# A change to a kernel

A Trainium2 kernel in Tile for eight cores. Each change is traced through the code before it is run; then its result is given, and at the end why.

## The inputs

From the reference program:

~~~python
kernel_name = 'mk_adj_resnorm_d4_adj_r2_b1cbf4'
~~~

The reference program's inputs, by name, type and shape, before any split over the cores:

~~~text
x: bfloat16 [8, 1024, 128]
adj: bfloat16 [1024, 1024]
L0_gnn_W: bfloat16 [128, 128]
L0_gnn_b_lin: bfloat16 [128]
L0_gnn_b: bfloat16 [128]
L1_gnn_W1: bfloat16 [256, 128]
L1_gnn_b1: bfloat16 [256]
L1_gnn_g1: bfloat16 [256]
L1_gnn_be1: bfloat16 [256]
L1_gnn_W2: bfloat16 [128, 256]
L1_gnn_b2: bfloat16 [128]
L1_gnn_g2: bfloat16 [128]
L1_gnn_be2: bfloat16 [128]
L2_gnn_W: bfloat16 [3, 128, 128]
L2_gnn_bias: bfloat16 [128]
L3_gnn_W: bfloat16 [128, 128]
L3_gnn_a: bfloat16 [256, 1]
~~~

## The kernel

This version passes the check below.

~~~python
from contextlib import ExitStack
from concourse import bass, mybir
from concourse.libnrt import PhysicalAddress, logical_to_physical_core_id
from concourse.replica_groups import get_dma_mask_from_physical
F32 = mybir.dt.float32
BF16 = mybir.dt.bfloat16
ACT = mybir.ActivationFunctionType
ALU = mybir.AluOpType
AX = mybir.AxisListType
N_CORES = 8
GROUPS = [list(range(N_CORES))]
NB = 8
S_BOUND = 60.0
def input_shard_spec():
    return {"x": (("core_a", "core_b", "hbm"), None, None)}
def _row(ap):
    return ap.rearrange("(o p) -> o p", o=1)
def kernel(tc, ins, outs):
    nc = tc.nc
    out = outs[0]
    V, S, T, G = nc.vector, nc.scalar, nc.tensor, nc.gpsimd
    with ExitStack() as es:
        sb = es.enter_context(tc.sbuf_pool(name="sb", bufs=1))
        wk = es.enter_context(tc.sbuf_pool(name="wk", bufs=3))
        ps = es.enter_context(tc.tile_pool(name="ps", bufs=1, space=bass.MemoryType.PSUM))
        def rsq(dst, var):
            S.activation(dst, var, ACT.Ln, bias=epsc[:])
            S.activation(dst, dst, ACT.Exp, scale=-0.5)
        def sbt(name, shape, dt=BF16):
            return sb.tile(shape, dt, name=name)
        def bank(name, b, shape, dt=F32):
            return ps.tile(shape, dt, name=name, offset=b * 2048)
        adjT = sbt("adjT", [128, NB, NB, 128])
        drec = sbt("drec", [128, NB, 129], F32)
        rec1 = sbt("rec1", [128, NB, 2, 3], F32)
        rec2 = sbt("rec2", [128, NB, 1, 3], F32)
        es.enter_context(tc.manual_schedule())
        S.preload_act_table_set("natural_log_exp_and_others")
        cc_scope = tc.collective(replica_groups=GROUPS, shared_outs=[adjT[:], drec[:], rec1[:], rec2[:]], sems=4)
        cc = cc_scope.__enter__()
        onesb = sbt("onesb", [128, 128])
        V.memset(onesb[:], 1.0)
        ident = sbt("ident", [128, 128])
        G.affine_select(out=ident[:], in_=onesb[:], compare_op=ALU.is_equal, fill=0.0, base=0, pattern=[[-1, 128]], channel_multiplier=1)
        epsc = sbt("epsc", [128, 1], F32)
        V.memset(epsc[:], 1e-5)
        nonesb = sbt("nonesb", [128, 128])
        V.memset(nonesb[:], -1.0)
        xs = sbt("xs", [128, NB, 128])
        for h in range(2):
            nc.sync.dma_start(out=xs[:, 4 * h:4 * h + 4], in_=ins["x"][0][512 * h:512 * h + 512, :].rearrange("(j p) c -> p j c", p=128))
        w0 = sbt("w0", [128, 128])
        nc.scalar.dma_start(out=w0[:], in_=ins["L0_gnn_W"][:, :])
        brow = sbt("brow", [1, 2, 128])
        blc = sbt("blc", [128, 1])
        nc.scalar.dma_start(out=blc[:], in_=ins["L0_gnn_b_lin"][:].rearrange("(p o) -> p o", o=1))
        adjn = sbt("adjn", [128, NB, 1024])
        adjo = sbt("adjo", [128, 1024])
        pid = nc.sync.partition_id()
        pid_g = G.partition_id()
        nc.sync.dma_start(out=adjn[:, 0, :], in_=ins["adj"][0:128, :])
        nc.sync.dma_start(out=adjo[:], in_=ins["adj"][bass.ds(pid * 128, 128), :])
        dgo = sbt("dgo", [128, 128])
        nc.sync.dma_start(out=dgo[:], in_=ins["adj"][bass.ds(pid * 128, 128), bass.ds(pid * 128, 128)])
        for q in range(1, 8):
            nc.sync.dma_start(out=adjn[:, q, :], in_=ins["adj"][q * 128:(q + 1) * 128, :])
        nc.scalar.dma_start(out=brow[:, 0, :], in_=_row(ins["L0_gnn_b_lin"][:]))
        nc.scalar.dma_start(out=brow[:, 1, :], in_=_row(ins["L0_gnn_b"][:]))
        b2col = sbt("b2col", [128, 1])
        nc.sync.dma_start(out=b2col[:], in_=ins["L2_gnn_bias"][:].rearrange("(p o) -> p o", o=1))
        w1n = sbt("w1n", [128, 2, 128])
        nc.sync.dma_start(out=w1n[:], in_=ins["L1_gnn_W1"][:, :].rearrange("(k p) d -> p k d", p=128))
        w2n = sbt("w2n", [128, 256])
        nc.sync.dma_start(out=w2n[:], in_=ins["L1_gnn_W2"][:, :])
        w3 = sbt("w3", [128, 128])
        nc.sync.dma_start(out=w3[:], in_=ins["L3_gnn_W"][:, :])
        a12 = sbt("a12", [128, 2])
        nc.sync.dma_start(out=a12[:], in_=ins["L3_gnn_a"][:, :].rearrange("(k p) o -> p (k o)", p=128))
        wl2 = sbt("wl2", [128, 3, 128])
        nc.sync.dma_start(out=wl2[:], in_=ins["L2_gnn_W"][:, :, :].rearrange("k f o -> f k o"))
        gcols = sbt("gcols", [128, 6])
        for nm, k, o in (("L1_gnn_g1", 2, 0), ("L1_gnn_be1", 2, 2), ("L1_gnn_g2", 1, 4), ("L1_gnn_be2", 1, 5)):
            nc.sync.dma_start(out=gcols[:, o:o + k], in_=ins[nm][:].rearrange("(k p) -> p k", p=128))
        cmat = sbt("cmat", [128, 128])
        G.tensor_scalar(cmat[:], ident[:], -1.0 / 128, None, ALU.add)
        identf = sbt("identf", [128, 128], F32)
        G.tensor_copy(identf[:], ident[:])
        onesf = sbt("onesf", [1, 128], F32)
        G.memset(onesf[:], 1.0)
        umask = sbt("umask", [128, 128])
        lmask = sbt("lmask", [128, 128])
        G.affine_select(out=umask[:], in_=onesb[:], compare_op=ALU.is_gt, fill=0.0, base=0, pattern=[[-1, 128]], channel_multiplier=1)
        G.affine_select(out=lmask[:], in_=onesb[:], compare_op=ALU.is_gt, fill=0.0, base=0, pattern=[[1, 128]], channel_multiplier=-1)
        st1 = sbt("st1", [128, 4, 6], F32)
        snd1 = sbt("snd1", [128, 2, 3], F32)
        snd2 = sbt("snd2", [128, 1, 3], F32)
        G.memset(snd1[:, :, 0:1], 1.0)
        G.memset(snd2[:, :, 0:1], 1.0)
        G.memset(st1[:, 3, 0:1], 512.0)
        warm = bank("warm", 7, [128, 4, 128])
        for i in range(7):
            T.matmul(warm[:], onesb[:], onesb[:].rearrange("p (a b) -> p a b", a=1).broadcast_to([128, 4, 128]), start=True, stop=True)
        xT = sbt("xT", [128, 1024])
        hT = sbt("hT", [128, 1024])
        blf = sbt("blf", [128, 1], F32)
        V.tensor_copy(blf[:], blc[:])
        ptx = []
        for h in range(2):
            pt = bank("pt_x%d" % h, (4, 0)[h], [128, 4, 128], BF16)
            ptx.append(pt)
            for j in range(4):
                T.transpose(pt[:, j, :], xs[:, 4 * h + j, :], ident[:])
            V.tensor_copy(xT[:, h * 512:(h + 1) * 512], pt[:].rearrange("p j c -> p (j c)"))
        for q in range(2):
            p = [bank("ph%d%d" % (q, i), ((6, 5), (2, 3))[q][i], [128, 256]) for i in range(2)]
            for i in range(2):
                T.matmul(p[i][:], w0[:], xT[:, q * 512 + i * 256:q * 512 + i * 256 + 256], start=True, stop=True)
            S.activation(hT[:, q * 512:q * 512 + 256], p[0][:], ACT.Identity, bias=blf[:])
            V.tensor_scalar(hT[:, q * 512 + 256:q * 512 + 512], p[1][:], blf[:], None, ALU.add)
        mb = sbt("mb", [128, NB, 1024])
        def make_mb(j, eng):
            eng.tensor_scalar(mb[:, j, :], adjn[:, j, :], 1e16, -1e16, ALU.mult, ALU.add)
        pS = {}
        def score(i):
            pS[i] = bank("pS", 2 * (i % 2), [128, 1024])
            for q in range(2):
                T.matmul(pS[i][:, q * 512:(q + 1) * 512], hT[:, i * 128:(i + 1) * 128], hT[:, q * 512:(q + 1) * 512], start=True, stop=True)
        score(0)
        pa = bank("pa", 5, [128, NB, 128], BF16)
        for i in range(NB):
            T.transpose(pa[:, i, :], adjo[:, i * 128:(i + 1) * 128], ident[:])
        adjTo = sbt("adjTo", [128, NB, 128])
        S.copy(adjTo[:], pa[:])
        score(1)
        hn = sbt("hn", [128, NB, 128])
        bsum = sbt("bsum", [1, 1, 128])
        ph2 = [bank("ph2%d" % q, 6 + q, [128, 4, 128]) for q in range(2)]
        def natural(q):
            T.matmul(ph2[q][:], onesb[0:1, :], bsum[:].broadcast_to([1, 4, 128]), start=True, stop=False)
            for j in range(4):
                T.matmul(ph2[q][:, j, :], xT[:, (4 * q + j) * 128:(4 * q + j + 1) * 128], w0[:], start=False, stop=(j == 3))
        dgm = sbt("dgm", [128, 128])
        drow = sbt("drow", [1, 128], F32)
        dsnd = sbt("dsnd", [128, 129], F32)
        dD = sbt("dD", [128, NB, 128])
        gf = sbt("gf", [128, 6], F32)
        dga = sbt("dga", [128, 2, 4, 128])
        dg = {}
        def deg_pool():
            own = bass.ds(pid_g * 128, 128)
            G.tensor_tensor(dga[:, 0], adjTo[:, 0:4, :], adjTo[:, 4:8, :], ALU.add)
            G.tensor_tensor(dga[:, 1], adjn[:, 0:4, own], adjn[:, 4:8, own], ALU.add)
        def deg_pe():
            prs = dg[0] = bank("prs", 7, [128, 128])
            T.matmul(prs[0:1, :], nonesb[:, 0:1], dgm[:], start=True, stop=False)
            for i in range(8):
                T.matmul(prs[0:1, :], onesb[:, 0:1], dga[:, i // 4, i % 4, :], start=False, stop=(i == 7))
        def deg_act():
            S.activation(drow[:], dg[0][0:1, :], ACT.Ln, bias=1.0)
            S.activation(drow[:], drow[:], ACT.Exp, scale=-0.5)
        def dinv_pe():
            pbc = dg[1] = bank("pbc", 7, [128, 129])
            T.matmul(pbc[:, 0:128], onesf[:], drow[:], start=True, stop=True)
            T.matmul(pbc[:, 128:129], drow[:], onesf[:, 0:1], start=True, stop=True)
        def dinv_send():
            S.copy(dsnd[:], dg[1][:])
            cc.remote_dma_broadcast_einops(drec[:], dsnd[:], remote_sem=cc.sems[1], repeat="R p f -> S p R f")
            cc.wait_inc(cc.sems[1], 16, acquire=[drec[:]])
        dinvc = drec[:, :, 128]
        x1b = sbt("x1b", [128, NB, 128])
        x1s = sbt("x1s", [128, NB, 128])
        zall = sbt("zall", [128, NB, 128], F32)
        mv = sbt("mv0", [128, NB, 2], F32)
        rs0 = sbt("rs0", [128, NB], F32)
        rsd = sbt("rsd", [128, NB], F32)
        pA = [None, None]
        adjd = sbt("adjd", [128, NB, 128])
        sm, nmx, pr, rsum, pT, pTs, pO = {}, {}, {}, {}, {}, {}, {}
        nmxa = sbt("nmxa", [128, NB], F32)
        rsua = sbt("rsua", [128, NB], F32)
        rina = sbt("rina", [128, NB], F32)
        nba = sbt("nba", [128, NB], F32)
        def smax(i):
            sm[i] = wk.tile([128, 1024], F32, name="sm")
            nmx[i] = nmxa[:, i:i + 1]
            V.tensor_tensor_reduce(out=sm[i][:], in0=pS[i][:], in1=mb[:, i, :], scale=-1.0, scalar=3e38, op0=ALU.add, op1=ALU.min, accum_out=nmx[i])
        def expo(i):
            pr[i] = wk.tile([128, 1024], BF16, name="pr")
            rsum[i] = rsua[:, i:i + 1]
            S.activation(pr[i][:], sm[i][:], ACT.Exp, bias=nmx[i], scale=-1.0, accum_out=rsum[i])
        def trans(i):
            pT[i] = bank("pT", {1: 6, 3: 6, 5: 6, 7: 2}.get(i, 4), [128, NB, 128], BF16)
            for m in range(NB):
                T.transpose(pT[i][:, m, :], pr[i][:, m * 128:(m + 1) * 128], ident[:])
        def evac(i):
            pTs[i] = wk.tile([128, NB, 128], BF16, name="pTs")
            if i == 6:
                S.copy(pTs[i][:], pT[i][:])
            elif i in (1, 7):
                V.tensor_copy(pTs[i][:, 0:4], pT[i][:, 0:4])
                S.copy(pTs[i][:, 4:8], pT[i][:, 4:8])
            else:
                V.tensor_copy(pTs[i][:], pT[i][:])
        def pv(i):
            pO[i] = bank("pO", {2: 0, 3: 1, 4: 7, 5: 3, 7: 0}.get(i, 5), [128, 128])[:]
            for m in range(NB):
                T.matmul(pO[i], pTs[i][:, m, :], hn[:, m, :], start=(m == 0), stop=(m == NB - 1))
        rinv, stt = {}, {}
        def recip(i, n=1):
            for k in range(i, i + n):
                rinv[k] = rina[:, k:k + 1]
            V.reciprocal(rina[:, i:i + n], rsua[:, i:i + n])
        def resid(i):
            V.scalar_tensor_tensor(zall[:, i, :], pO[i], rinv[i], xs[:, i, :], ALU.mult, ALU.add)
        def stats(i):
            stt[i] = wk.tile([128, 6], F32, name="st")
            V.bn_stats(stt[i][:], zall[:, i, :])
        def aggr(i):
            V.bn_aggr(mv[:, i, :], stt[i][:])
        def norm(a, b):
            rsq(rs0[:, a:b], mv[:, a:b, 1])
        def scaled(a, b, eng):
            eng.tensor_tensor(rsd[:, a:b], rs0[:, a:b], dinvc[:, a:b], ALU.mult)
            for j in range(a, b):
                eng.tensor_scalar(x1s[:, j, :], zall[:, j, :], mv[:, j, 0:1], rsd[:, j:j + 1], ALU.subtract, ALU.mult)
        def plain(a, b, eng):
            for j in range(a, b):
                eng.tensor_scalar(x1b[:, j, :], zall[:, j, :], mv[:, j, 0:1], rs0[:, j:j + 1], ALU.subtract, ALU.mult)
        def agg(j, q):
            own = 4 * q <= j < 4 * q + 4
            if j == 0:
                pA[q] = bank("pA%d" % q, 6 + q, [128, 512])
            if own:
                lo = j - 4 * q
                ops = [(0, lo, adjT[:, 4 * q:j, j, :]), (lo, lo + 1, adjd[:, j, :]), (lo + 1, 4, adjT[:, j + 1:4 * q + 4, j, :])]
            else:
                ops = [(0, 4, adjT[:, 4 * q:4 * q + 4, j, :])]
            ops = [o for o in ops if o[1] > o[0]]
            for n_, (a, b, rhs) in enumerate(ops):
                T.matmul(pA[q][:, a * 128:b * 128], x1s[:, j, :], rhs, start=(j == 0 and n_ == 0), stop=(j == NB - 1 and n_ == len(ops) - 1), skip_group_check=True)
        make_mb(0, G)
        G.tensor_tensor(bsum[:], brow[:, 0:1, :], brow[:, 1:2, :], ALU.add)
        make_mb(1, G)
        make_mb(2, G)
        G.tensor_tensor(dgm[:], dgo[:], ident[:], ALU.mult)
        cc.remote_dma_broadcast_einops(adjT[:].rearrange("p r m n -> p r (m n)"), adjTo[:].rearrange("p m n -> p (m n)"), remote_sem=cc.sems[0], repeat="R p f -> S p R f")
        for j in range(3, 6):
            make_mb(j, G)
        deg_pool()
        make_mb(6, G)
        make_mb(7, G)
        def keep_warm(b, n):
            w = bank("warm", b, [128, 4, 128])
            for i in range(n):
                T.matmul(w[:], onesb[:], onesb[:].rearrange("p (a b) -> p a b", a=1).broadcast_to([128, 4, 128]), start=True, stop=True)
        wT = sbt("wT", [128, NB, 128])
        w1T, w2T, w3T, wl2T = wT[:, 0:2, :], wT[:, 2:4, :], wT[:, 4, :], wT[:, 5:8, :]
        ng = sbt("ng", [128, 2], F32)
        smax(0)
        expo(0)
        smax(1)
        natural(0)
        score(2)
        natural(1)
        expo(1)
        for q in range(2):
            S.copy(hn[:, 4 * q:4 * q + 4, :], ph2[q][:])
        def x1sc(j, eng):
            if eng is S:
                S.activation(x1s[:, j, :], zall[:, j, :], ACT.Identity, bias=nba[:, j:j + 1], scale=rsd[:, j:j + 1])
            else:
                eng.tensor_scalar(x1s[:, j, :], zall[:, j, :], mv[:, j, 0:1], rsd[:, j:j + 1], ALU.subtract, ALU.mult)
        def scale2(a, eng):
            eng.tensor_tensor(rsd[:, a:a + 2], rs0[:, a:a + 2], dinvc[:, a:a + 2], ALU.mult)
        def negb(a, b):
            V.scalar_tensor_tensor(nba[:, a:b], mv[:, a:b, 0], -1.0, rsd[:, a:b], ALU.mult, ALU.mult)
        trans(0)
        score(3)
        smax(2)
        evac(0)
        recip(0)
        score(4)
        trans(1)
        pv(0)
        smax(3)
        expo(2)
        evac(1)
        recip(1)
        score(5)
        trans(2)
        resid(0)
        smax(4)
        expo(3)
        evac(2)
        score(6)
        pv(1)
        trans(3)
        smax(5)
        expo(4)
        deg_pe()
        smax(6)
        expo(5)
        score(7)
        evac(3)
        deg_act()
        trans(4)
        dinv_pe()
        pv(2)
        trans(5)
        pv(3)
        smax(7)
        expo(6)
        cc.wait_inc(cc.sems[0], 16, acquire=[adjT[:]])
        for j in range(NB):
            G.tensor_tensor(adjd[:, j, :], adjT[:, j, j, :], ident[:], ALU.add)
        dinv_send()
        expo(7)
        evac(4)
        stats(0)
        resid(1)
        trans(6)
        pv(4)
        stats(1)
        aggr(0)
        aggr(1)
        norm(0, 2)
        evac(5)
        recip(2, 3)
        evac(6)
        trans(7)
        pv(5)
        scaled(0, 2, G)
        resid(2)
        resid(3)
        evac(7)
        pv(6)
        pv(7)
        stats(2)
        stats(3)
        aggr(2)
        aggr(3)
        norm(2, 4)
        resid(4)
        recip(5, 3)
        resid(5)
        agg(0, 0)
        agg(0, 1)
        scale2(2, G)
        x1sc(2, G)
        stats(4)
        stats(5)
        negb(3, 4)
        x1sc(3, S)
        aggr(4)
        aggr(5)
        norm(4, 6)
        resid(6)
        resid(7)
        stats(6)
        stats(7)
        scale2(4, V)
        aggr(6)
        aggr(7)
        norm(6, 8)
        x1sc(4, V)
        x1sc(5, V)
        pwt = [bank("pwt", 1, [128, 2, 128], BF16)]
        for k in range(2):
            T.transpose(pwt[0][:, k, :], w1n[:, k, :], ident[:])
        scale2(6, V)
        x1sc(6, V)
        x1sc(7, V)
        S.copy(wT[:, 0:2, :], pwt[0][:, 0:2, :])
        G.tensor_copy(gf[:], gcols[:])
        G.tensor_scalar(ng[:], gf[:, 0:2], -1.0, None, ALU.mult)
        for j, q in ((1, 0), (1, 1), (2, 0), (2, 1), (3, 0), (3, 1), (4, 0), (4, 1), (5, 0), (6, 0), (7, 0), (5, 1), (6, 1), (7, 1)):
            agg(j, q)
        plain(0, 8, G)
        ag = sbt("ag", [128, 1024])
        for q in range(2):
            V.tensor_tensor(ag[:, q * 512:(q + 1) * 512].rearrange("p (r n) -> p r n", r=4), pA[q][:].rearrange("p (r n) -> p r n", r=4), drec[:, 4 * q:4 * q + 4, 0:128], ALU.mult)
        pH = [[bank("pH%d%d" % (k, q), 2 * q + k, [128, 512]) for q in range(2)] for k in range(2)]
        for q in range(2):
            for k in (1, 0):
                T.matmul(pH[k][q][:], wT[:, k, :], ag[:, q * 512:(q + 1) * 512], start=True, stop=True)
        keep_warm(6, 4)
        junk = sbt("junk", [128, 512])
        asum = sbt("asum", [128, 3], F32)
        def act_stats(dst, src):
            S.activation(junk[:], src, ACT.Identity, accum_out=asum[:, 0:1])
            S.activation(junk[:], src, ACT.Square, accum_out=asum[:, 1:2])
            S.activation(dst[:, 1:2], asum[:, 0:1], ACT.Copy, scale=1.0 / 512)
            S.activation(asum[:, 2:3], asum[:, 0:1], ACT.Square, scale=512.0 ** -0.5)
            S.activation(dst[:, 2:3], asum[:, 2:3], ACT.Identity, bias=asum[:, 1:2], scale=-1.0)
        V.bn_stats(st1[:, 0, :], pH[0][0][:])
        V.bn_stats(st1[:, 2, :], pH[1][1][:])
        V.bn_stats(st1[:, 1, :], pH[0][1][:])
        act_stats(st1[:, 3, :], pH[1][0][:])
        V.bn_aggr(snd1[:, 1, 1:3], st1[:, 2:4, :].rearrange("p a b -> p (a b)")[:, 0:9])
        V.bn_aggr(snd1[:, 0, 1:3], st1[:, 0:2, :].rearrange("p a b -> p (a b)"))
        pwt2 = bank("pwt2", 4, [128, 6, 128], BF16)
        def bn_send(snd, rec, sem):
            cc.remote_dma_broadcast_einops(rec[:].rearrange("p r k t -> p r (k t)"), snd[:].rearrange("p k t -> p (k t)"), remote_sem=sem, repeat="R p f -> S p R f")
            cc.wait_inc(sem, 16, acquire=[rec[:]])
        wa1r = sbt("wa1r", [128, 128])
        wa2 = sbt("wa2", [128, 2])
        wcc = sbt("wcc", [128, 4, 128])
        wl2c, w3c = wcc[:, 0:3, :], wcc[:, 3, :]
        b2c = sbt("b2c", [128, 1], F32)
        dbc = sbt("dbc", [128, 1024])
        bnd = sbt("bnd", [1, 3], F32)
        flag = sbt("flag", [1, 1], mybir.dt.int32)
        dU = sbt("dU", [128, NB, 128])
        dL = sbt("dL", [128, NB, 128])
        def fill1():
            for k, src in enumerate((w2n[:, 0:128], w2n[:, 128:256], w3[:], wl2[:, 0, :], wl2[:, 1, :], wl2[:, 2, :])):
                T.transpose(pwt2[:, k, :], src, ident[:])
            S.copy(wT[:, 2:8, :], pwt2[:])
        pcc = bank("pcc", 4, [128, 4, 128])
        pwa = bank("pwa", 5, [128, 258])
        def fill2_pe():
            T.matmul(pwa[:, 256:258], wT[:, 4, :], a12[:], start=True, stop=True)
            T.matmul(pwa[:, 0:128], wT[:, 4, :], a12[:, 0:1].broadcast_to([128, 128]), start=True, stop=True)
            T.matmul(pwa[:, 128:129], cmat[:], b2col[:], start=True, stop=True)
            for k in range(4):
                T.matmul(pcc[:, k, :], wT[:, 5 + k if k < 3 else 4, :], cmat[:], start=True, stop=True)
        def fill2_act():
            S.copy(wa2[:], pwa[:, 256:258])
            S.copy(b2c[:], pwa[:, 128:129])
            S.copy(wa1r[:], pwa[:, 0:128])
            S.copy(wcc[:], pcc[:])
        def fill3():
            p = bank("pwn", 5, [128, 2])
            for k in range(2):
                T.matmul(p[0:1, k:k + 1], wa2[:, k:k + 1], wa2[:, k:k + 1], start=True, stop=True)
            S.copy(bnd[:, 0:2], p[0:1, :])
            G.tensor_tensor(bnd[:, 2:3], bnd[:, 0:1], bnd[:, 1:2], ALU.add)
            G.tensor_scalar(flag[:], bnd[:, 2:3], S_BOUND * S_BOUND / 130.0, None, ALU.is_gt)
        def ddiag():
            for j in range(NB):
                G.tensor_tensor(dD[:, j, :], adjn[:, j, j * 128:(j + 1) * 128], ident[:], ALU.mult)
        pdb = {}
        def diag_rows():
            for q in range(2):
                pdb[q] = bank("pdb%d" % q, 4 + q, [128, 512])
                T.matmul(pdb[q][:], onesb[:], dD[:, 4 * q:4 * q + 4, :], start=True, stop=True)
        def diag_copy(q):
            S.copy(dbc[:, q * 512:(q + 1) * 512], pdb[q][:])
        def dparts(lo, hi):
            for j in range(lo, hi):
                G.tensor_tensor(dU[:, j, :], adjT[:, j, j, :], umask[:], ALU.mult)
                G.tensor_tensor(dL[:, j, :], adjT[:, j, j, :], lmask[:], ALU.mult)
        bn_send(snd1, rec1, cc.sems[2])
        ddiag()
        dparts(0, 1)
        fill1()
        fill2_pe()
        keep_warm(6, 6)
        tot1 = sbt("tot1", [128, 2, 2], F32)
        nmg1 = sbt("nmg1", [128, 2], F32)
        rst1 = sbt("rst1", [128, 2], F32)
        sc1 = sbt("sc1", [128, 2], F32)
        sh1 = sbt("sh1", [128, 2], F32)
        for k in range(2):
            V.bn_aggr(tot1[:, k, :], rec1[:, :, k, :])
        rsq(rst1[:], tot1[:, :, 1])
        V.tensor_tensor(nmg1[:], tot1[:, :, 0], ng[:], ALU.mult)
        V.tensor_tensor(sc1[:], rst1[:], gf[:, 0:2], ALU.mult)
        V.scalar_tensor_tensor(sh1[:, 1:2], rst1[:, 1:2], nmg1[:, 1:2], gf[:, 3:4], ALU.mult, ALU.add)
        S.activation(sh1[:, 0:1], rst1[:, 0:1], ACT.Identity, bias=gf[:, 2:3], scale=nmg1[:, 0:1])
        hr = sbt("hr", [128, 2, 1024])
        hrb = sbt("hrb", [128, 256])
        for q, w in ((0, 512), (1, 256)):
            sl = slice(q * 512, (q + 1) * 512)
            S.activation(hr[:, 0, sl], pH[0][q][:], ACT.Relu, bias=sh1[:, 0:1], scale=sc1[:, 0:1])
            hr1 = wk.tile([128, 512], BF16, name="hr1")
            V.tensor_scalar(hr1[:, 0:w], pH[1][q][:, 0:w], sc1[:, 1:2], sh1[:, 1:2], ALU.mult, ALU.add)
            V.tensor_scalar(hr[:, 1, q * 512:q * 512 + w], hr1[:, 0:w], 0.0, None, ALU.max)
        S.activation(hrb[:], pH[1][1][:, 256:512], ACT.Relu, bias=sh1[:, 1:2], scale=sc1[:, 1:2])
        pOT = [bank("pOT%d" % q, 6 + q, [128, 512]) for q in range(2)]
        for q in range(2):
            T.matmul(pOT[q][:], wT[:, 2, :], hr[:, 0, q * 512:(q + 1) * 512], start=True, stop=False)
            if q == 0:
                T.matmul(pOT[q][:], wT[:, 3, :], hr[:, 1, 0:512], start=False, stop=True)
        T.matmul(pOT[1][:, 0:256], wT[:, 3, :], hr[:, 1, 512:768], start=False, stop=False)
        T.matmul(pOT[1][:, 256:512], wT[:, 3, :], hrb[:], start=False, stop=True)
        fill2_act()
        fill3()
        diag_rows()
        diag_copy(0)
        dparts(1, 4)
        keep_warm(2, 2)
        V.bn_stats(st1[:, 0, :], pOT[0][:])
        V.bn_stats(st1[:, 1, :], pOT[1][:])
        V.bn_aggr(snd2[:, 0, 1:3], st1[:, 0:2, :].rearrange("p a b -> p (a b)"))
        bn_send(snd2, rec2, cc.sems[3])
        zT = sbt("zT", [128, 1024])
        nlm = sbt("nlm", [128, 1], F32)
        pZ = [bank("pZ%d" % e, e, [128, 2, 128]) for e in range(4)]
        for e in range(4):
            T.matmul(pZ[e][:], ident[:], x1b[:, 2 * e:2 * e + 2, :], start=True, stop=False)
        V.tensor_scalar(nlm[:], snd2[:, 0, 1:2], -1.0, None, ALU.mult)
        V.tensor_scalar(zT[:, 512:1024], pOT[1][:], snd2[:, 0, 1:2], None, ALU.subtract)
        S.activation(zT[:, 0:512], pOT[0][:], ACT.Identity, bias=nlm[:])
        dparts(4, 8)
        keep_warm(4, 4)
        unsafe = [nc.values_load(flag[0:1, 0:1], engines=[mybir.EngineType.PE, mybir.EngineType.Activation, mybir.EngineType.DVE], min_val=0, max_val=1)]
        tot2 = sbt("tot2", [128, 2], F32)
        nmg2 = sbt("nmg2", [128, 1], F32)
        rst2 = sbt("rst2", [128, 1], F32)
        sh2 = sbt("sh2", [128, 1])
        csc = sbt("csc", [128, 128])
        V.bn_aggr(tot2[:], rec2[:, :, 0, :])
        rsq(rst2[:], tot2[:, 1:2])
        diag_copy(1)
        V.scalar_tensor_tensor(nmg2[:], snd2[:, 0, 1:2], tot2[:, 0:1], gf[:, 4:5], ALU.subtract, ALU.mult)
        V.tensor_scalar(csc[:], cmat[:], rst2[:], gf[:, 4:5], ALU.mult, ALU.mult)
        V.scalar_tensor_tensor(sh2[:], rst2[:], nmg2[:], gf[:, 5:6], ALU.mult, ALU.add)
        x2b = sbt("x2b", [128, NB, 128])
        def ln_half(name, q, pz, dst, mid=lambda: None, post=lambda: None):
            mvv = sbt("mv%s%d" % (name, q), [128, 4, 2], F32)
            st = sbt("st%s%d" % (name, q), [128, 2, 6], F32)
            rsv = sbt("rs%s%d" % (name, q), [128, 4], F32)
            for j in range(2):
                V.bn_stats(st[:, j, :], pz[2 * q][:, j, :])
                S.activation(junk[:, 0:128], pz[2 * q + 1][:, j, :], ACT.Square, scale=128.0 ** -0.5, accum_out=mvv[:, 2 + j, 1:2])
            for j in range(2):
                V.bn_aggr(mvv[:, j, :], st[:, j, :])
            mid()
            rsq(rsv[:], mvv[:, :, 1])
            post()
            for j in range(2):
                S.activation(dst[:, 4 * q + 2 + j, :], pz[2 * q + 1][:, j, :], ACT.Copy, scale=rsv[:, 2 + j:3 + j])
            def apply():
                for j in range(2):
                    V.tensor_scalar(dst[:, 4 * q + j, :], pz[2 * q][:, j, :], rsv[:, j:j + 1], None, ALU.mult)
            return apply
        for e in range(4):
            for j in range(2):
                T.matmul(pZ[e][:, j, :], zT[:, (2 * e + j) * 128:(2 * e + j + 1) * 128], csc[:], start=False, stop=False)
            T.matmul(pZ[e][:], sh2[:].broadcast_to([128, 128]), cmat[:].rearrange("p (a d) -> p a d", a=1).broadcast_to([128, 2, 128]), start=False, stop=True)
        keep_warm(4, 4)
        ap0 = ln_half("a", 0, pZ, x2b)
        ap1 = ln_half("a", 1, pZ, x2b)
        ap0()
        x2T = sbt("x2T", [128, 1024])
        x2r = sbt("x2r", [128, 1024])
        def l2_tr(q):
            p = bank("pg0%d" % q, (4, 2)[q], [128, 4, 128], BF16)
            for j in range(4):
                T.transpose(p[:, j, :], x2b[:, 4 * q + j, :], ident[:])
            V.tensor_copy(x2T[:, q * 512:(q + 1) * 512], p[:].rearrange("p j c -> p (j c)"))
        def l2_x(q):
            sl = slice(q * 512, (q + 1) * 512)
            V.tensor_tensor(g[0][:, sl], x2T[:, sl], dbc[:, sl], ALU.mult)
            V.tensor_scalar(x2r[:, sl], x2T[:, sl], b2c[:], None, ALU.add)
        l2_tr(0)
        ap1()
        g = [sbt("g%d" % k, [128, 1024]) for k in range(3)]
        seq = [(0, 0), (2, 0), (1, 0), (1, 1), (0, 1), (2, 1)]
        gb = {(0, 0): 4, (2, 0): 5, (1, 0): 6, (1, 1): 7, (0, 1): 2, (2, 1): 3}
        xrT = x2r[:].rearrange("d (c p t) -> d c t p", c=4, t=2)
        gT = [t[:].rearrange("d (c p t) -> d c t p", c=4, t=2) for t in g]
        pZ2 = [bank("pZ2%d" % e, (0, 1, 4, 5)[e], [128, 2, 128]) for e in range(4)]
        x3b = sbt("x3b", [128, NB, 128])
        def l2_g(n_):
            k, q = seq[n_]
            b0 = 4 * q
            pg = bank("pg%d%d" % (k, q), gb[(k, q)], [128, 512])
            if k == 1:
                ops = [(m, b0, min(m, b0 + 4), adjT[:, b0:min(m, b0 + 4), m, :]) for m in range(NB) if min(m, b0 + 4) > b0]
            else:
                ops = [(m, max(m + 1, b0), b0 + 4, adjT[:, max(m + 1, b0):b0 + 4, m, :]) for m in range(NB) if max(m + 1, b0) < b0 + 4]
            dg = (None, dU, dL)[k]
            ops += [(m, m, m + 1, dg[:, m, :]) for m in range(b0, b0 + 4)]
            ops.sort(key=lambda o: o[0])
            for t, (m, lo, hi, rhs) in enumerate(ops):
                T.matmul(pg[:, (lo - b0) * 128:(hi - b0) * 128], x2b[:, m, :], rhs, start=(t == 0), stop=(t == len(ops) - 1), skip_group_check=True)
            sl = slice(q * 512, (q + 1) * 512)
            if n_ % 2:
                S.copy(g[k][:, sl], pg[:])
            else:
                V.tensor_copy(g[k][:, sl], pg[:])
        def l2_z(q, mid):
            for j in range(4):
                c, t = (4 * q + j) // 2, j % 2
                T.matmul(pZ2[c][:, t, :], xrT[:, c, t, :], ident[:], start=(t == 0), stop=False, skip_group_check=True)
            mid()
            for k in (0, 2, 1):
                for j in range(4):
                    c, t = (4 * q + j) // 2, j % 2
                    T.matmul(pZ2[c][:, t, :], gT[k][:, c, t, :], wl2c[:, k, :], start=False, stop=(t == 1 and k == 1), skip_group_check=True)
        l2_g(1)
        l2_x(0)
        l2_g(2)
        l2_tr(1)
        l2_g(3)
        l2_x(1)
        l2_z(0, lambda: None)
        ap0 = ln_half("b", 0, pZ2, x3b)
        l2_g(5)
        ap0()
        x3T = sbt("x3T", [128, 1024])
        x3v = x3T[:].rearrange("p (c a t) -> p c t a", c=4, t=2)
        psc = [bank("psc%d" % q, 6 + q, [128, 4, 2]) for q in range(2)]
        ps1 = [bank("ps1%d" % q, q, [128, 512]) for q in range(2)]
        pw = [bank("pw%d" % q, 2 + q, [128, 4, 128]) for q in range(2)]
        rho = sbt("rho", [128, 1024])
        rr = sbt("rr", [128, NB], F32)
        f2 = sbt("f2", [128, NB], F32)
        whe = sbt("whe", [128, NB, 129])
        def l3_tr(q):
            b0 = 4 * q
            pt3 = bank("pt3%d" % q, 2 + q, [128, 2, 2, 128], BF16)
            for j in range(4):
                T.transpose(pt3[:, j // 2, j % 2, :], x3b[:, b0 + j, :], ident[:])
            (S.copy if q else V.tensor_copy)(x3v[:, 2 * q:2 * q + 2], pt3[:])
        def l3_pe(q):
            b0 = 4 * q
            for j in range(4):
                T.matmul(psc[q][:, j, :], x3T[:, (b0 + j) * 128:(b0 + j + 1) * 128], wa2[:], start=True, stop=True)
            T.matmul(ps1[q][:], wa1r[:], x3T[:, q * 512:(q + 1) * 512], start=True, stop=True)
            for j in range(4):
                T.matmul(pw[q][:, j, :], x3T[:, (b0 + j) * 128:(b0 + j + 1) * 128], w3c[:], start=True, stop=True)
        def l3_in(q):
            b0 = 4 * q
            S.activation(rr[:, b0:b0 + 4], psc[q][:, :, 1], ACT.Exp, scale=0.8)
            S.activation(rho[:, q * 512:(q + 1) * 512], ps1[q][:], ACT.Exp, scale=-0.8)
        def l3_f2(q):
            b0 = 4 * q
            S.activation(f2[:, b0:b0 + 4], psc[q][:, :, 1], ACT.Exp, scale=0.2)
            S.activation(whe[:, b0:b0 + 4, 128:129], psc[q][:, :, 1:2], ACT.Exp, scale=0.2)
        def l3_whe(lo, hi):
            for j in range(lo, hi):
                S.activation(whe[:, j, 0:128], pw[j // 4][:, j % 4, :], ACT.Copy, scale=f2[:, j:j + 1])
        t3 = sbt("t3", [128, 2, NB, 512])
        def l3_max(eng, h, lo, hi):
            for m in range(lo, hi):
                eng.tensor_scalar(t3[:, h, m, :], rho[:, h * 512:(h + 1) * 512], rr[:, m:m + 1], None, ALU.max)
        def l3_max2(m):
            V.tensor_scalar(t3[:, :, m, :], rho[:].rearrange("p (h n) -> p h n", h=2), rr[:, m:m + 1], None, ALU.max)
        p3 = sbt("p3", [128, 4, NB, 256])
        def l3_mask(eng, c, lo, hi):
            eng.tensor_tensor(p3[:, c, lo:hi].rearrange("p m (r n) -> p m r n", r=2), t3[:, c // 2, lo:hi, (c % 2) * 256:(c % 2) * 256 + 256].rearrange("p m (r n) -> p m r n", r=2), adjT[:, 2 * c:2 * c + 2, lo:hi].rearrange("p r m n -> p m r n"), ALU.mult)
        l2_z(1, lambda: l3_tr(0))
        ap1 = ln_half("b", 1, pZ2, x3b, lambda: l3_pe(0), lambda: l3_in(0))
        ap1()
        l3_f2(0)
        l3_max(V, 0, 0, 4)
        for c in (0, 1):
            l3_mask(G, c, 0, 2)
            l3_mask(V, c, 2, 4)
        l3_whe(0, 1)
        keep_warm(7, 4)
        l3_tr(1)
        keep_warm(7, 2)
        l3_pe(1)
        l3_whe(1, 2)
        l3_in(1)
        l3_whe(2, 4)
        keep_warm(4, 4)
        l3_max(V, 0, 4, 6)
        l3_f2(1)
        l3_whe(4, 8)
        cc_scope.__exit__(None, None, None)
        every = adjn[:].rearrange("p (c r) (s n) -> p c (r s) n", c=4, s=4)
        c2 = es.enter_context(tc.collective(replica_groups=GROUPS, shared_outs=[adjn[:]], sems=4))
        z3 = sbt("z3", [128, NB, 128], F32)
        vv3 = sbt("vv3", [128, NB, 2], F32)
        rs3 = sbt("rs3", [128, NB], F32)
        pO3 = {}
        with tc.If(unsafe[0] > 0):
            for i in range(NB):
                pe = bank("pe", 4, [128, 1024])
                for q in range(2):
                    sl = slice(q * 512, (q + 1) * 512)
                    T.matmul(pe[:, sl], wa2[:, 1:2].broadcast_to([128, 128]), x3T[:, sl], start=True, stop=False)
                    T.matmul(pe[:, sl], x3T[:, i * 128:(i + 1) * 128], wa2[:, 0:1].broadcast_to([128, 512]), start=False, stop=True)
                lr = wk.tile([128, 1024], F32, name="sm")
                V.tensor_copy(lr[:], pe[:])
                V.scalar_tensor_tensor(lr[:], lr[:], 0.2, lr[:], ALU.mult, ALU.max)
                fmx = wk.tile([128, 1], F32, name="nmx")
                fsm = wk.tile([128, 1024], F32, name="sm")
                V.tensor_tensor_reduce(out=fsm[:], in0=lr[:], in1=mb[:, i, :], scale=-1.0, scalar=3e38, op0=ALU.add, op1=ALU.min, accum_out=fmx[:])
                fpr = wk.tile([128, 1024], BF16, name="pr")
                S.activation(fpr[:], fsm[:], ACT.Exp, bias=fmx[:], scale=-1.0)
                pf = bank("pf", 6, [128, NB, 128], BF16)
                for m in range(NB):
                    T.transpose(pf[:, m, :], fpr[:, m * 128:(m + 1) * 128], ident[:])
                V.tensor_copy(adjT[:, i], pf[:])
            V.memset(rho[:], 1.0)
            V.memset(rr[:], 0.0)
            for q in range(2):
                V.tensor_copy(whe[:, 4 * q:4 * q + 4, 0:128], pw[q][:])
            V.memset(whe[:, :, 128:129], 1.0)
            V.memset(t3[:], 1.0)
            for r in range(4):
                V.tensor_copy(p3[:, r // 2, :, (r % 2) * 128:(r % 2) * 128 + 128], adjT[:, r])
        def l3_pv(c, lo, hi):
            p3v = p3[:, c].rearrange("p m (a t) -> p m t a", t=2)
            if lo == 0:
                pO3[c] = bank("pO3_%d" % c, (0, 1, 6, 7)[c], [128, 2, 129])
            for t in range(2):
                for m in range(lo, hi):
                    T.matmul(pO3[c][:, t, :], p3v[:, m, t, :], whe[:, m, :], start=(t == 0 and m == 0), stop=(t == 1 and m == NB - 1), skip_group_check=True)
        rin3 = sbt("rin3", [128, NB], F32)
        def l3_rec(c):
            V.reciprocal(rin3[:, 2 * c:2 * c + 2], pO3[c][:, :, 128])
        def l3_res(j):
            V.scalar_tensor_tensor(z3[:, j, :], pO3[j // 2][:, j % 2, 0:128], rin3[:, j:j + 1], x3b[:, j, :], ALU.mult, ALU.add)
        def l3_resid(c):
            l3_rec(c)
            l3_res(2 * c)
            l3_res(2 * c + 1)
        def l3_norm(c):
            for j in (2 * c, 2 * c + 1):
                S.activation(junk[:, 0:128], z3[:, j, :], ACT.Square, scale=128.0 ** -0.5, accum_out=vv3[:, j, 1:2])
            l3_rs(c)
        def l3_rs(c):
            rsq(rs3[:, 2 * c:2 * c + 2], vv3[:, 2 * c:2 * c + 2, 1])
        def l3_out(c, dve):
            for t in range(2):
                j = 2 * c + t
                dst = every[:, c, 0, t * 128:t * 128 + 128]
                if t in dve:
                    V.tensor_scalar(dst, z3[:, j, :], rs3[:, j:j + 1], None, ALU.mult)
                else:
                    S.activation(dst, z3[:, j, :], ACT.Copy, scale=rs3[:, j:j + 1])
        l3_max2(6)
        l3_max2(7)
        l3_mask(G, 1, 4, 6)
        l3_mask(G, 1, 6, 8)
        l3_mask(V, 0, 4, 8)
        l3_pv(0, 0, 4)
        l3_pv(0, 4, 8)
        l3_max(V, 1, 0, 4)
        l3_rec(0)
        l3_max(V, 1, 4, 5)
        l3_pv(1, 0, 8)
        keep_warm(2, 5)
        l3_mask(G, 2, 0, 2)
        l3_mask(G, 2, 2, 3)
        l3_mask(G, 3, 0, 2)
        l3_mask(G, 3, 2, 3)
        l3_res(0)
        l3_res(1)
        l3_norm(0)
        l3_max(V, 1, 5, 6)
        l3_rec(1)
        l3_pv(2, 0, 3)
        l3_mask(V, 2, 3, 8)
        l3_pv(2, 3, 8)
        l3_out(0, (0,))
        l3_res(2)
        l3_res(3)
        l3_pv(3, 0, 3)
        l3_norm(1)
        l3_mask(V, 3, 3, 8)
        l3_pv(3, 3, 8)
        l3_rec(2)
        l3_res(4)
        l3_out(1, (0,))
        l3_res(5)
        l3_norm(2)
        l3_resid(3)
        st3 = sbt("st3", [128, 2, 6], F32)
        V.bn_stats(st3[:, 0, :], z3[:, 6, :])
        l3_out(2, (0,))
        V.bn_stats(st3[:, 1, :], z3[:, 7, :])
        for t in range(2):
            V.bn_aggr(vv3[:, 6 + t, :], st3[:, t, :])
        l3_rs(3)
        l3_out(3, (0,))
        for arm in tc.SwitchCoreId([mybir.EngineType.Pool]):
            node, rank = arm.node_id_4, arm.logical % N_CORES
            phys = [logical_to_physical_core_id(arm.logical - rank + r, node) for r in range(N_CORES)]
            dst = PhysicalAddress.from_phys(phys[0], node_id=node)
            masks = [get_dma_mask_from_physical(p, phys[0]) for p in phys]
            if rank == 0:
                c2.wait_entry_barrier(synchronizes=[])
            for c in range(4):
                if rank:
                    c2.remote_dma(every[:, c, rank, :], every[:, c, 0, :], remote_sem=c2.sems[c], pid=dst.pnc, routing_id=dst.rid, dma_engine_mask=masks[rank])
            if rank == 0:
                for c in range(4):
                    c2.wait_inc(c2.sems[c], sum(m.bit_count() for m in masks[1:]), acquire=[every[:, c]])
        with tc.If(pid == 0):
            for c in range(4):
                nc.sync.dma_start(out=out[:, c * 256:(c + 1) * 256, :].rearrange("r (p t) d -> p r (t d)", t=2), in_=every[:, c])
~~~

## The check

Each version is built for the chip and then run in the instruction-level simulator with its race detector on. The run must end, and the outputs must be finite and agree with the reference within bounds. A version can fail by a data race, a semaphore race, a deadlock, NaN or inf, wrong values, a read of memory that it has not written, or a refusal by the build. The simulator fills memory that was never written with NaN and refuses most reads of bytes that still belong to an earlier tile. Tile gives a tile its slot at its first write; tiles of one tag take their slots in the order in which the code first writes them, while other ready work may be reordered; a deadlock over slots is found when the kernel is built. The race detector takes semaphore waits and drains, with what follows from them, as order. Queue order serves between TensorE's matmuls and transposes, except in the row-tile case below; on another engine it does not order a compute instruction's write after an earlier compute instruction's read, whatever the distance. It also counts as data races, when nothing orders them, two engines on one PSUM bank and 32-partition quadrant, reads included; two matmuls from different row tiles of one tiling mode into one bank and quadrant; and two Pool instructions in which different Q7 cores both read or both write the same 16 partitions, the cores being counted from each operand's start partition. A wait on an engine's compute instruction covers its earlier compute instructions. Most reads of SBUF or PSUM bytes last written under another tensor's name are refused, padding included.

## Change 1, to the kernel above

~~~diff
--- before.py
+++ after.py
@@ -703,6 +703,18 @@
             for t in range(2):
                 for m in range(lo, hi):
                     T.matmul(pO3[c][:, t, :], p3v[:, m, t, :], whe[:, m, :], start=(t == 0 and m == 0), stop=(t == 1 and m == NB - 1), skip_group_check=True)
+        nrr = sbt("nrr", [128, 2], F32)
+        whr = sbt("whr", [128, 2, 129])
+        def l3_relu():
+            S.activation(nrr[:], rr[:, 4:6], ACT.Copy, scale=-1.0)
+            for i in range(2):
+                S.activation(t3[:, 1, 4 + i, :], rho[:, 512:1024], ACT.Relu, bias=nrr[:, i:i + 1])
+            for i in range(2):
+                S.activation(whr[:, i, :], whe[:, 4 + i, :], ACT.Copy, scale=rr[:, 4 + i:5 + i])
+        def l3_pvr(c):
+            for t in range(2):
+                for i in range(2):
+                    T.matmul(pO3[c][:, t, :], adjT[:, 2 * c:2 * c + 2, 4 + i, :].rearrange("p r (b t) -> p t r b", t=2)[:, t], whr[:, i, :], start=False, stop=False, skip_group_check=True)
         rin3 = sbt("rin3", [128, NB], F32)
         def l3_rec(c):
             V.reciprocal(rin3[:, 2 * c:2 * c + 2], pO3[c][:, :, 128])
@@ -735,7 +747,7 @@
         l3_pv(0, 4, 8)
         l3_max(V, 1, 0, 4)
         l3_rec(0)
-        l3_max(V, 1, 4, 5)
+        l3_relu()
         l3_pv(1, 0, 8)
         keep_warm(2, 5)
         l3_mask(G, 2, 0, 2)
@@ -745,15 +757,16 @@
         l3_res(0)
         l3_res(1)
         l3_norm(0)
-        l3_max(V, 1, 5, 6)
         l3_rec(1)
         l3_pv(2, 0, 3)
+        l3_pvr(2)
         l3_mask(V, 2, 3, 8)
         l3_pv(2, 3, 8)
         l3_out(0, (0,))
         l3_res(2)
         l3_res(3)
         l3_pv(3, 0, 3)
+        l3_pvr(3)
         l3_norm(1)
         l3_mask(V, 3, 3, 8)
         l3_pv(3, 3, 8)
~~~

### Trace

**1. The diff, hunk by hunk.**
- Hunk 1 adds tiles `nrr` [128,2] F32 and `whr` [128,2,129] BF16 in pool `sb` (bufs=1), and two helpers. `l3_relu` writes `nrr`, `t3[:, 1, 4:6, :]` and `whr` on the ScalarE queue, reading `rr`, `rho` and `whe`. `l3_pvr(c)` issues four matmuls into `pO3[c]`, with `adjT` as stationary operand and `whr` as moving operand.
- Hunk 2 replaces `l3_max(V, 1, 4, 5)` by `l3_relu()`.
- Hunk 3 removes `l3_max(V, 1, 5, 6)` and adds `l3_pvr(2)` after `l3_pv(2, 0, 3)` and `l3_pvr(3)` after `l3_pv(3, 0, 3)`. Banks 6 and 7 are touched, by `(0, 1, 6, 7)[c]`. No explicit semaphore or tag changes.

**2. Is every element of `t3[:, 1]` still produced?** The masks for c = 2, 3 read `t3[:, c // 2, lo:hi, ...]`, so h = 1. Blocks m = 0..3 come from `l3_max(V, 1, 0, 4)`; m = 6, 7 from `l3_max2(6)` and `l3_max2(7)`, which write both halves. Blocks 4 and 5 formerly came from the two removed calls. They now come from `t3[:, 1, 4 + i, :]` with i = 0, 1, each 512 wide from `rho[:, 512:1024]`, the same h = 1 range. All eight blocks are covered before `l3_mask(V, 2, 3, 8)`. Half h = 0 of blocks 4 and 5 still comes from `l3_max(V, 0, 4, 6)`.

**3. Is the new value algebraically the old one?** Old: max(rho, rr). New: the activation computes func(scale·in + bias), so relu(rho − rr), which equals max(rho, rr) − rr. After the mask the missing term is rr·adj for m = 4, 5. In the product with `whe` this is the sum over partitions of adj·(rr·whe). `whr[:, i, :]` is `whe[:, 4 + i, :]` scaled by `rr[:, 4 + i:5 + i]`, per partition, and the contraction runs over partitions. Thus the term matches provided each helper matmul uses the right `adjT` columns and appears once for each of c = 2, 3. It must be absent for c = 0, 1, whose h = 0 tiles keep the plain max; no `l3_pvr(0)` or `l3_pvr(1)` is called.

**4. Do the stationary columns line up?** The mask writes `p3[:, c, m]` as (r n) with r = 2, n = 128, from `adjT[:, 2 * c:2 * c + 2, m]`. The product reads `"p m (a t) -> p m t a"`, so output row a at parity t is column 2a + t of 256. Since 128 is even, a = 64r + b and n = 2b + t. The new operand splits n as `(b t)` and orders `p t r b`, then takes `[:, t]`: shape [128, 2, 64], flat order 64r + b. For c = 2, t = 1, a = 0: r = 0, n = 1, the source block is rank 4. For a = 64: r = 1, n = 1, rank 5. For a = 127: r = 1, n = 127. These agree with columns 1, 129 and 255 of `p3`.

**5. Is that operand legal?** The partition comes from dim 0 alone. The later steps are 1024 elements (one r, 8·128) and 2, within the row of 8192, below the 16-bit limit. Free count is 2·64 = 128, matching 128 output partitions. Moving operand is 129 wide, the output 129 fp32 columns at t·129, 258·4 = 1032 bytes in one bank. Stationary and moving are both BF16. The Trainium skill's SBUF page describes an operand as one start address with step/count pairs in up to four dimensions, so a two-level free pattern is expressible. Whether the builder refuses a stationary operand with two free dims is not shown by any printed line; that is a residual risk.

**6. Does the accumulation group survive?** In `l3_pv(2, 0, 3)` the first matmul (t = 0, m = 0) has start true and clears the bank's bits, the t = 1 matmuls then overwrite their clear columns. All 258 columns are therefore written before `l3_pvr(2)`, whose four matmuls carry start=False and add. Then `l3_pv(2, 3, 8)` adds m = 3..7 and stops at t = 1, m = 7. For c = 3 the order is the same in bank 7. As the Trainium skill's PSUM page states, a matmul without the first flag adds where the bit is set. `keep_warm(2, 5)` touches bank 2 only. Readers `l3_rec(2)` and `l3_resid(3)` come after the final pieces.

**7. Who writes the inputs of the new reads?** `rr[:, 4:6]` is from `l3_in(1)`; `rho[:, 512:1024]` likewise. `whe[:, 4:6, 128]` is from `l3_f2(1)` and columns 0..127 from `l3_whe(4, 8)`. `nrr` is written in full by the first activation before its two uses; `whr` both slices in full by the i loop before `l3_pvr`. `adjT` was filled by the broadcast and acquired long before.

**8. Are the new same-engine dependencies ordered?** Queue order on ScalarE does not make `nrr` visible as a bias. Only `tc.manual_schedule()` is in force, fixing order; Tile records every read-after-write by tile access and emits semaphores for it. The kernel has no explicit wait around `f2` and `l3_whe` either, and that chain has the identical shape. VectorE's mask waits on ScalarE's `t3` writes; TensorE waits on `whr`. The removed VectorE writes carried no hand-written wait.

**9. Could the moved work close a cycle?** ScalarE's `l3_relu` needs only `rr`, `rho`, `whe` and earlier `t3` accesses. All were issued before it. TensorE's `l3_pvr(2)` needs `whr`, earlier in text; ScalarE's later `l3_norm(0)` needs VectorE's `l3_res`, which needs `l3_pv(0, ...)`, again earlier. Every edge points backwards in the text.

**10. What does the unsafe branch do?** It sets `rho` = 1, `rr` = 0, `t3` = 1 and puts probabilities into `adjT`. Then `nrr` = −0, relu(1) = 1 in blocks 4 and 5, and `whr` = 0 times finite values. The extra matmuls add zero, so the fallback result is unchanged.

**11. Numerics, tables and space.** All terms are positive, so the split does not cancel in the sums. `whr` is rounded to BF16 as `whe` is, both for columns 0..127 and for the denominator column 128. Relu and Copy are filler functions in every set, and Relu is already used under the same preload. A per-partition F32 `scale` on Copy appears in `l3_whe`. Growth is about 0.6 KiB; the printed tiles sum to roughly 190 KiB against about 208 usable, so the space suffices.

**12. Weighing.** No data fault was found. The riskiest new access is the parity-split `adjT` stationary operand; it closes on `"p m (a t) -> p m t a"` matching `"p r (b t) -> p t r b"`. What remains is a builder restriction on that operand's free dims. The forecast is that the version passes.

Verdict before the run: it passes the check (chance of passing: 87 in 100).

### Result

The version was refused by the build.

~~~text
AssertionError: matmul: the stationary operand (lhsT) lowers to [[8192, 128], [1024, 2], [2, 64]], which must be a [K, M] pattern with exactly one free dimension (got 3 dims including the partition dim); slice or rearrange lhsT so its free dims merge (the compiler back end: "RHS AP can only have one free dimension")
~~~

## Trying a fix

Steps 5 and 12 named this risk. In the message, [8192, 128] is the partition dim, [1024, 2] the rank and [2, 64] one parity of `adjT`; 1024 is not 64·2, so they cannot merge. A repair needs evenly spaced columns; a staged copy keeps M at 128.

~~~diff
--- before.py
+++ after.py
@@ -706,4 +706,5 @@
         nrr = sbt("nrr", [128, 2], F32)
         whr = sbt("whr", [128, 2, 129])
+        adr = sbt("adr", [128, 2, 512])
         def l3_relu():
             S.activation(nrr[:], rr[:, 4:6], ACT.Copy, scale=-1.0)
@@ -712,8 +713,10 @@
             for i in range(2):
                 S.activation(whr[:, i, :], whe[:, 4 + i, :], ACT.Copy, scale=rr[:, 4 + i:5 + i])
+            for i in range(2):
+                S.copy(adr[:, i, :].rearrange("p (r n) -> p r n", r=4), adjT[:, 4:8, 4 + i, :])
         def l3_pvr(c):
             for t in range(2):
                 for i in range(2):
-                    T.matmul(pO3[c][:, t, :], adjT[:, 2 * c:2 * c + 2, 4 + i, :].rearrange("p r (b t) -> p t r b", t=2)[:, t], whr[:, i, :], start=False, stop=False, skip_group_check=True)
+                    T.matmul(pO3[c][:, t, :], adr[:, i, (c - 2) * 256:(c - 1) * 256].rearrange("p (a t) -> p t a", t=2)[:, t, :], whr[:, i, :], start=False, stop=False, skip_group_check=True)
         rin3 = sbt("rin3", [128, NB], F32)
         def l3_rec(c):
~~~

The stationary operand becomes one free dim of step 2 and count 128, as in `l3_pv`. `adr` holds ranks 4 to 7, so c = 2 and 3 take columns 0:256 and 256:512. It adds 2 KiB to about 190 KiB, below 208. The copies follow the fallback's writes of `adjT` and precede both readers. No bank, count or semaphore changes. Small risks are a hidden second refusal or the bounds on values. Chance of passing: 92 in 100.

The patched version passed the check.

The run confirms that the build accepts `adr` as the stationary operand and that the values stay in bounds, with no race, deadlock or space fault; the patched version was not run on a chip. The patch cures the fault for the check. Both VectorE calls stay removed and every helper matmul stays. The price is two 512-wide ScalarE copies ahead of `l3_norm(0)` in its queue and 2 KiB per partition.

## Why change 1 failed

The deciding rule comes from the build's message: a stationary operand must be a [K, M] pattern with exactly one free dimension. Before the change, `l3_pv` took its stationary columns from `p3`, where the mask had already packed the two ranks 128 elements apart, so each parity was one run of step 2 and count 128. `adjT` entered matmuls only as a moving operand.

On a chip. The build refuses this version, so no program exists and nothing reaches a chip.

The trace in hindsight. Step 5 went wrong. It computed the right steps, "1024 elements (one r, 8·128) and 2", and named the question of two free dims. It then leaned on the general four-dim operand layout from the SBUF page, which does not establish what a matmul's stationary operand accepts. Step 12 carried this as a residual and still forecast a pass.

The printed code gave a warning, though not the rule: the other stationary operands have one free run each, such as `p3v[:, m, t, :]`, `xrT[:, c, t, :]` and `x1s[:, j, :]`. Gapped multi-rank slices such as `adjT[:, 4 * q:4 * q + 4, j, :]` appear in matmuls only as moving operands. The new line was the first to move such a slice to the stationary side.

Step 11's "All terms are positive" is false for columns 0..127: `whe[:, j, 0:128]` comes from `w3c`, which `cmat` centres, so its values can have both signs. What holds is that the two parts of the weight, relu(rho − rr) and rr, are never negative, so the split itself adds no cancellation. Step 4's column mapping holds; the patched version keeps it.

To carry over. When a change makes a new view the stationary operand of a matmul, multiply out its step and count per free dim and check that they merge into one. Two free dims merge only where the outer step is the inner step times the inner count, or where one of the counts is 1. The slice here, across an outer axis with a gap, does not merge, although slices of that kind are accepted as moving operands.
